# A change to a kernel

A Trainium2 kernel in raw Bass. Each change is traced through the code before it is run; then its result is given, and at the end why.

## The inputs

From the reference program:

~~~python
kernel_name = 'mk_flamingo_gated_d1_seqx_r2_793fd1'
~~~

The reference program's inputs, by name, type and shape:

~~~text
x: float32 [4, 1024, 1024]
ctx_1024: float32 [4, 1024, 512]
g_xattn: float32 [1]
g_ffn: float32 [1]
L0_xattn_in_proj_w: float32 [1024, 512]
L0_xattn_conv_w: float32 [1024, 4]
L0_xattn_conv_b: float32 [1024]
L0_xattn_x_proj_w: float32 [64, 1024]
L0_xattn_dt_proj_w: float32 [1024, 32]
L0_xattn_dt_proj_b: float32 [1024]
L0_xattn_A_log: float32 [1024, 16]
L0_xattn_D: float32 [1024]
L0_ffn_gate_w: float32 [32, 1024]
L0_ffn_gate_bias: float32 [32]
L0_ffn_w1: float32 [32, 1024, 512]
L0_ffn_w2: float32 [32, 512, 1024]
L0_ffn_w3: float32 [32, 1024, 512]
L0_ffn_shared_gate: float32 [1024, 1024]
L0_ffn_shared_up: float32 [1024, 1024]
L0_ffn_shared_down: float32 [1024, 1024]
~~~

## The kernel

This version passes the check below. Parts that the changes do not touch are left out, as marked.

~~~python
from contextlib import ExitStack
import concourse.bass as bass
from concourse import mybir
P = 128
B, L, DM = 4, 1024, 512
DI, NST, DR, DC = 1024, 16, 32, 4
H, F, FS = 1024, 512, 1024
NE, TOPK, NG, TG = 32, 4, 4, 2
CAP = 2 * (2 * 512 * TOPK // NE)
NT = B * L
SCALE, EPS = 2.0, 1e-5
ET = DI // P
KD = DM // P
KH = H // P
# ... lines 15 to 17 left out
HB = 512
NEWTON = 3
# ... lines 20 to 23 left out
TB = 32
NC = L // TB
# ... lines 26 to 33 left out
def after(eng, sem, value):
    if isinstance(value, int):
        if value > 0:
            eng.wait_ge(sem, value)
    else:
        assert value.min_val > 0
        eng.wait_ge(sem, value)
# ... lines 41 to 57 left out
class Steps:
    def __init__(self, eng, sem, per):
        self.eng, self.sem, self.per, self.n, self.turn = eng, sem, per, 0, 0
    def start(self, turn):
        self.turn, self.n = turn, 0
# ... lines 63 to 66 left out
    def then(self, ins, gate=None):
# ... lines 68 to 70 left out
        if gate is not None:
            self.eng.sem_inc(gate, 1)
def inverse_root(st, dve, y, var, tmp):
    st.then(dve.tensor_scalar(tmp[:, 0:1], var, EPS, None, ALU.add))
    st.then(dve.tensor_scalar(tmp[:, 1:2].bitcast(I32), tmp[:, 0:1].bitcast(I32), 1, None, ALU.arith_shift_right))
    st.then(dve.tensor_scalar(y.bitcast(I32), tmp[:, 1:2].bitcast(I32), -1.0, float(0x5F3759DF), ALU.mult, ALU.add))
    for _ in range(NEWTON):
        st.then(dve.scalar_tensor_tensor(out=tmp[:, 1:2], in0=y, scalar=y, in1=tmp[:, 0:1], op0=ALU.mult, op1=ALU.mult))
        st.then(dve.tensor_scalar(tmp[:, 1:2], tmp[:, 1:2], -0.5, 1.5, ALU.mult, ALU.add))
        st.then(dve.tensor_tensor(y, y, tmp[:, 1:2], ALU.mult))
def inverse_roots(st, dve, y, var, tmp):
    st.then(dve.tensor_scalar(tmp[:, 0, :], var, EPS, None, ALU.add))
    st.then(dve.tensor_scalar(tmp[:, 1, :].bitcast(I32), tmp[:, 0, :].bitcast(I32), 1, None, ALU.arith_shift_right))
    st.then(dve.tensor_scalar(y.bitcast(I32), tmp[:, 1, :].bitcast(I32), -1.0, float(0x5F3759DF), ALU.mult, ALU.add))
    for _ in range(NEWTON):
        st.then(dve.tensor_tensor(tmp[:, 1, :], y, y, ALU.mult))
        st.then(dve.tensor_tensor(tmp[:, 1, :], tmp[:, 1, :], tmp[:, 0, :], ALU.mult))
        st.then(dve.tensor_scalar(tmp[:, 1, :], tmp[:, 1, :], -0.5, 1.5, ALU.mult, ALU.add))
        st.then(dve.tensor_tensor(y, y, tmp[:, 1, :], ALU.mult))
def mamba_inputs(nc, io, dr):
# ... lines 91 to 101 stand in the diff
        a_neg = sb("a_neg", [P, ET, NST + 1])
        ident = sb("ident1", [P, P])
# ... lines 104 to 122 stand in the diff
        vT = psV[:].rearrange("p (t c) -> p t c", c=P)
        s_w = sem("p1_weights")
        s_first = sem("p1_first_operands")
        s_w2 = sem("p1_in_proj_rest")
        s_ctx = sem("p1_ctx_loaded")
        s_psx = sem("p1_in_projected")
        s_cv = sem("p1_conv_steps")
        s_conv = sem("p1_conv_done")
# ... lines 131 to 136 stand in the diff
        s_exp = sem("p1_exp_done")
        s_ln = sem("p1_ln_done")
        s_cs = sem("p1_correction_steps")
        s_cor = sem("p1_correction")
        s_lc = sem("p1_log1p")
        s_dl = sem("p1_delta")
        s_du = sem("p1_du")
        s_dutr = sem("p1_du_transposed")
        s_duhi = sem("p1_du_heads")
        s_dulo = sem("p1_du_rests")
        s_dust = [sem(f"p1_du_stored{i}") for i in range(2)]
        s_st = [sem(f"p1_delta_stored{i}") for i in range(SR)]
        s_ust = [sem(f"p1_u_stored{i}") for i in range(2 * ET)]
        s_xs = sem("p1_x_loaded_for_stats")
        s_bn = sem("p1_bn_stats")
        s_fence = sem("p1_dve_gate")
        s_mv = sem("p1_mean_and_variance")
        s_rt = sem("p1_root_steps")
        s_z = sem("p1_z_scales")
        s_xz = [sem(f"p1_xz_loaded{i}") for i in range(2)]
        s_sz = sem("p1_gate")
        s_sztr = sem("p1_gate_transposed")
        s_szev = sem("p1_gate_copied")
        s_szst = sem("p1_gate_stored")
        s_bttr = sem("p1_b_transposed")
        s_bthi = sem("p1_b_heads")
        s_btlo = sem("p1_b_rests")
        s_btst = sem("p1_b_stored")
        s_a = sem("p1_a")
        s_a2 = sem("p1_a2")
        s_ast = sem("p1_a_stored")
        block = ctx.enter_context(nc.Block())
        f32 = lambda ap: ap.bitcast(F32)
        def steps(body):
            for s in range(Q + DUT + 1):
                body(s)
        def on_tile(s, lag, do):
            if 0 <= s - lag < Q:
                do(s - lag)
        def passed(s, lag):
            return min(max(s - lag + 1, 0), Q)
        def batch_at(s, et):
            return s // ET - 1 if s % ET == et and 0 < s // ET <= B else None
        def u_at(q, start=0, size=L):
            return u[:, (q // ET) % 2, q % ET, start:start + size]
        def times_u(eng, q):
# ... lines 183 to 195 stand in the diff
                sp.dma_start(dst, src).then_inc(s_w, 16)
            sp.dma_start(ctxT[:, 0, :, HB:L], ctx_src[0][:, :, HB:L]).then_inc(s_ctx, 16)
            sp.dma_start(w_in[:, :, HB:DI], w_src[:, :, HB:DI]).then_inc(s_w2, 16)
            def x_tile(q):
                return io["x"][q // ET, (q % ET) * P:(q % ET + 1) * P, :]
            def load_stats(q):
                after(sp, s_bn, q)
                sp.dma_start(xs[:], x_tile(q)).then_inc(s_xs, 16)
            def load_z(q):
                after(sp, s_sztr, q - 1)
                sp.dma_start(xz[:, q % 2, :], x_tile(q)).then_inc(s_xz[q % 2], 16)
            def load_ctx(b):
                after(sp, s_psx, (b - 1) * ET)
                sp.dma_start(ctxT[:, b % 2], ctx_src[b]).then_inc(s_ctx, 16)
            def store_u(q):
                sp.wait_ge(s_u, q + 1)
                sp.dma_start(dr["u"][q], u_at(q)).then_inc(s_ust[q % (2 * ET)], 16)
            def store_c(b):
                sp.wait_ge(s_xd, b + 1)
                sp.dma_start(dr["c"][b], xd[DR + NST:DR + 2 * NST, :]).then_inc(s_cst, 16)
            def store_b(b):
                sp.wait_ge(s_bthi, b + 1)
                sp.wait_ge(s_btlo, b + 1)
                for c in range(4):
                    sp.dma_start(dr["bT"][b, c].rearrange("(t p) n -> p t n", p=P), f32(bT[:, c % 2])).then_inc(s_btst, 16)
            def store_delta(q):
                sp.wait_ge(s_dl, q + 1)
                sp.dma_start(dr["dl"][q], rbuf[:, q % SR, :]).then_inc(s_st[q % SR], 16)
            def store_gate(q):
                sp.wait_ge(s_szev, q + 1)
                sp.dma_start(dr["szT"][q], szT[:]).then_inc(s_szst, 16)
            def store_du(q):
                for part, ready in ((0, s_duhi), (1, s_dulo)):
                    sp.wait_ge(ready, q + 1)
                    sp.dma_start(dr["duT"][q, part].rearrange("(t p) e -> p t e", p=P), f32(duT[:, part]))\
                        .then_inc(s_dust[part], 16)
            def step(s):
                on_tile(s, 0, load_stats)
                on_tile(s, DUT, store_du)
                if s % ET == 1 and s // ET + 1 < B:
                    load_ctx(s // ET + 1)
                on_tile(s, XP, store_u)
                on_tile(s, LOG + 1, store_delta)
                b = batch_at(s, 3)
                if b is not None:
                    store_c(b)
                b = batch_at(s, 4)
                if b is not None:
                    store_b(b)
                on_tile(s, ZS - 1, load_z)
                on_tile(s, SZT, store_gate)
# ... lines 247 to 250 left out
            sp.wait_ge(s_cst, 16 * B)
            sp.wait_ge(s_btst, 64 * B)
            for s in s_ust:
                sp.wait_ge(s, 16 * B // 2)
            for s in s_st:
                sp.wait_ge(s, 16 * Q // SR)
            for s in (*s_dust, s_szst):
                sp.wait_ge(s, 16 * Q)
        @block.tensor
        def _(pe):
            pe.wait_ge(s_first, 32)
            def in_proj(q, hb):
                b, et = q // ET, q % ET
                if et == 0 and hb == 0 and b:
                    pe.wait_ge(s_ctx, b * 16 + 16)
                if q == 0 and hb == 1:
                    pe.wait_ge(s_ctx, 16)
                if q == HB // P and hb == 0:
                    pe.wait_ge(s_w2, 16)
                if hb == 0:
                    after(pe, s_conv, q - 1)
                for k in range(KD):
                    mm = pe.matmul(psX[q % 2][:, hb * HB:(hb + 1) * HB], w_in[:, k, et * P:(et + 1) * P],
                                   ctxT[:, b % 2, k, hb * HB:(hb + 1) * HB], start=(k == 0), stop=(k == KD - 1))
                if hb:
                    mm.then_inc(s_psx, 1)
# ... lines 277 to 340 stand in the diff
                after(act, s_btst, b * 64)
                act.activation(bT[:, 0], vT[:, :, 0:NST], ACT.Copy).then_inc(s_bthi, 1)
            def u_silu(q):
# ... lines 344 to 351 stand in the diff
            def gate_copy(q):
                act.wait_ge(s_sztr, q + 1)
                after(act, s_szst, q * 16)
                act.activation(szT[:], vT, ACT.Copy).then_inc(s_szev, 1)
# ... lines 356 to 368 stand in the diff
                    for e in (q - 1, q):
                        act.activation(ebuf[:, e % SR, :], ebuf[:, e % SR, :], ACT.Exp, scale=-1.0).then_inc(s_exp, 1)
                    act.wait_ge(s_exp, q + 1)
                    after(act, s_dl, q - SR + 1)
                    for e in (q - 1, q):
                        act.activation(lbuf[:, e % SR, :], ebuf[:, e % SR, :], ACT.Ln, bias=1.0).then_inc(s_ln, 1)
            def step(s):
                on_tile(s, DUT, du_head)
                on_tile(s, USILU, u_silu)
                on_tile(s, ZS, z_silu)
                b = batch_at(s, 2)
# ... lines 380 to 389 stand in the diff
            cv = Steps(dve, s_cv, DC - 1)
            cs = Steps(dve, s_cs, 1)
            rt = Steps(dve, s_rt, 3 + 4 * NEWTON)
            def gate_stats(q):
                dve.wait_ge(s_xs, q * 16 + 16)
                after(dve, s_mv, q)
                dve.bn_stats(stats[:, 0:6], xs[:, 0:HB])
# ... lines 397 to 413 stand in the diff
                after(dve, s_ust[q % (2 * ET)], (q // (2 * ET)) * 16)
                after(dve, s_du, q - 2 * ET + 1)
                cv.start(q)
                cv.then(dve.tensor_scalar(u_at(q), px[:, :], conv_w[:, et, DC - 1:DC], conv_b[:, et:et + 1],
                                          ALU.mult, ALU.add))
                for k in range(1, DC):
                    ins = dve.scalar_tensor_tensor(out=u_at(q, k, L - k), in0=px[:, 0:L - k],
                                                   scalar=conv_w[:, et, DC - 1 - k:DC - k], in1=u_at(q, k, L - k),
                                                   op0=ALU.mult, op1=ALU.add)
                    if k < DC - 1:
                        cv.then(ins)
                    else:
                        ins.then_inc(s_conv, 1)
                cv.end()
            def correction(q):
                cs.start(q)
                dve.wait_ge(s_exp, q + 1)
                dve.wait_ge(s_ln, q + 1)
                after(dve, s_cor, q)
                cs.then(dve.tensor_scalar(cbuf[:], ebuf[:, q % SR, :], 1.0, 1.0, ALU.add, ALU.subtract))
                dve.tensor_tensor(ebuf[:, q % SR, :], ebuf[:, q % SR, :], cbuf[:], ALU.subtract).then_inc(s_cor, 1)
# ... lines 435 to 441 stand in the diff
                dve.tensor_tensor(bT[:, 1], vT[:, :, 0:NST], f32(bT[:, 0]), ALU.subtract).then_inc(s_btlo, 1)
# ... lines 443 to 457 stand in the diff
            steps(step)
        @block.gpsimd
        def _(pool):
            def delta(q):
                e = q % SR
                pool.wait_ge(s_ln, q + 1)
# ... lines 464 to 469 stand in the diff
            steps(lambda s: on_tile(s, LOG, delta))
def selective_scan(nc, io, dr):
    with ExitStack() as ctx:
        sb = lambda name, shape, dt=F32: ctx.enter_context(nc.sbuf_tensor(name, shape, dt))
        sem = Semaphores(nc, ctx)
        NU = B * ET
        SETS = NU * NST
        PARTS = 4
        CP = NC // PARTS
        HR = 3
        AHEAD, BEHIND = 3, 6
        GATED, ADDED, SKIPPED = 1, 3, 8
        ident = sb("ident2", [P, P])
        skip = sb("skip", [P, P])
        gate = sb("gate2", [P, 1])
        m = sb("m", [P, NST // GN, NC, TB, GN], F32R)
        duT = sb("du_taps", [P, NC, P], F32R)
        c = sb("c", [P, NST, L])
        ad = sb("ad", [P, 2, NST + 1])
        dl = sb("dl", [P, 2, L])
        dbu = sb("dbu", [P, 2, GN, L])
        h = sb("h", [P, HR, L])
        aux = sb("aux", [P, ET, P])
        xl = sb("xl", [P, ET, P])
        da = [ctx.enter_context(nc.psum_tensor(f"da{i}", [P, L], F32)) for i in range(2)]
        psb = ctx.enter_context(nc.psum_tensor("psb", [P, CP, TB, GN], F32))
        psy = ctx.enter_context(nc.psum_tensor("psy", [P, ET, P], F32))
# ... lines 497 to 525 left out
        def _(sp):
# ... lines 527 to 530 left out
            def load_du(i, r):
                after(sp, s_mm, (i - 1) * NST + NST - PARTS + r + 1 if i else 0)
                for k in range(4):
                    sp.dma_start(f32(duT[k * TB:(k + 1) * TB, r * CP:(r + 1) * CP, :]),
                                 dr["duT"][i, k // 2].rearrange("(k p) e -> p k e", p=TB)[:, r * CP:(r + 1) * CP, :])\
                        .then_inc(s_du[r], 16)
            def load_m(b, g):
# ... lines 538 to 541 left out
                src = dr["bT"][b].rearrange("k (c t) n -> k c t n", t=TB)
                for t in range(TB):
                    sp.dma_start(f32(m[t::TB, g, :, t, :]), src[:, :, t, g * GN:(g + 1) * GN]).then_inc(s_m[g], 16)
# ... lines 545 to 547 left out
            def tile_of(ap, b, et):
                return ap[b].rearrange("(t p) (e c) -> e p t c", p=P, c=P)[et]
# ... lines 550 to 555 left out
            def load_x(i):
                after(sp, s_xst, i * 16)
                sp.dma_start(xl[:], tile_of(io["x"], i // ET, i % ET)).then_inc(s_xl, 16)
# ... lines 559 to 576 left out
            for i in range(NU):
                b = i // ET + 1
                turn = i % ET == ET - 1 and b < B
# ... lines 580 to 608 left out
        def _(act):
            act.dma_start(gate[:], io["g_x"].partition_broadcast(P)).then_inc(s_c, 16)
            act.dma_start(ident[:], io["ident"]).then_inc(s_c, 16)
            act.wait_ge(s_c, 32)
            act.activation(gate[:], gate[:], ACT.Tanh).then_inc(s_gate, 1)
            def copy_input(k):
# ... lines 615 to 619 left out
                act.activation(dbu[:, g % 2, :, r * CP * TB:(r + 1) * CP * TB],
                               psb[:].rearrange("p c t n -> p n (c t)"), ACT.Copy).then_inc(s_ev, 1)
            def unit(i, n, k):
# ... lines 623 to 627 left out
                if n == 2:
                    after(act, s_skip, i)
                    act.activation(skip[:], ident[:], ACT.Copy, scale=ad[:, i % 2, NST:NST + 1]).then_inc(s_sk, 1)
# ... lines 631 to 634 left out
        def _(dve):
            for g in (0, 2):
                dve.memset(f32(m[:, g]), 0.0).then_inc(s_zero[g], 1)
            def gate_tile(i):
                dve.wait_ge(s_szl, i * 16 + 16)
                dve.wait_ge(s_ys, i * NST + NST)
                dve.scalar_tensor_tensor(out=aux[:], in0=psy[:], scalar=gate[:, 0:1], in1=aux[:],
                                         op0=ALU.mult, op1=ALU.mult).then_inc(s_gated, 1)
            def unit(i, n, k):
# ... lines 644 to 646 left out
                dve.tensor_tensor_scan(h[:, k % HR, :], da[k % 2][:, :], dbu[:, (k // GN) % 2, k % GN, :], 0.0, ALU.mult,
                                       ALU.add).then_inc(s_scan, 1)
# ... lines 649 to 654 left out
        def _(pool):
            for g in (1, 3):
                pool.memset(f32(m[:, g]), 0.0).then_inc(s_zero[g], 1)
            def add_x(i):
                pool.wait_ge(s_gated, i + 1)
                pool.wait_ge(s_xl, i * 16 + 16)
                pool.tensor_tensor(xl[:], xl[:], aux[:], ALU.add).then_inc(s_x1, 1)
            def unit(i, n, k):
# ... lines 663 to 665 left out
                pool.tensor_tensor(h[:, k % HR, :], h[:, k % HR, :], c[:, n, :], ALU.mult).then_inc(s_hc, 1)
# ... lines 667 to 671 left out
        def _(pe):
            pe.wait_ge(s_c, 32)
            def multiply_b(k):
# ... lines 675 to 680 left out
                for j in range(CP):
                    mm = pe.matmul(psb[:, j], duT[:, r * CP + j, :], m[:, g, r * CP + j], start=True, stop=True)
                mm.then_inc(s_mm, 1)
            def add_state(k):
# ... lines 685 to 688 left out
                for t in range(ET):
                    mm = pe.matmul(psy[:, t, :], h[:, k % HR, t * P:(t + 1) * P], ident[:], is_transpose=True,
                                   start=(n == 0 and t % 4 == 0), stop=(n == NST - 1 and t % 4 == 3))
                mm.then_inc(s_ys, 1)
                if n == SKIPPED:
                    pe.wait_ge(s_sk, i + 1)
                    pe.wait_ge(s_ut, i * 16 + 16)
                    for t in range(ET):
                        mm = pe.matmul(psy[:, t, :], ut[:, t * P:(t + 1) * P], skip[:], start=False, stop=False)
                    mm.then_inc(s_skip, 1)
# ... lines 699 to 703 left out
def shared_pass(nc, io, dr, part, slots, weights, out=None):
    route = part == 0
    with ExitStack() as ctx:
        nm = lambda name: f"{name}_s{part}"
        sb = lambda name, shape, dt=F32: ctx.enter_context(nc.sbuf_tensor(nm(name), shape, dt))
        ps = lambda name, shape: ctx.enter_context(nc.psum_tensor(nm(name), shape, F32))
        named = Semaphores(nc, ctx)
        sem = lambda name: named(nm(name))
        EG = NE // NG
        KF = HB // P
        WN = KH * HB
        raw = sb("raw", [P, 2, WN])
        wsp = sb("wsp", [P, 3, 2, WN], F32R)
        ident = sb("ident", [P, P])
# ... lines 718 to 721 left out
        sg = sb("sg", [P, HB])
        hT = sb("hT", [P, 2, KF, P], F32R)
        ac = sb("ac", [P, 2, H])
        psG, psU = ps("psG", [P, HB]), ps("psU", [P, HB])
        psO, psX, psH = ps("psO", [P, H]), ps("psXT", [P, 2, 4, P]), ps("psH", [P, KF, P])
        if route:
            psR = ps("psR", [P, HB])
# ... lines 729 to 732 left out
            bias = sb("bias", [P, NE])
# ... lines 734 to 739 left out
            stats, mv, root, rstd = sb("stats", [P, 12]), sb("mv", [P, 2]), sb("root", [P, 2]), sb("rstd", [P, 1])
# ... lines 741 to 755 left out
        NC = 8 if route else 2
# ... lines 757 to 783 left out
        if out is not None:
# ... lines 785 to 791 left out
        def _(sp):
            consts = [(gate[:], io["g_f"].partition_broadcast(P)), (ident[:], io["ident"])]
            if route:
                consts += [(tri[:], io["tri"]), (iota[:], io["iota"].partition_broadcast(P)),
                           (lower[:].rearrange("p a b -> p (a b)"), io["lower"].partition_broadcast(P)),
                           (bias[:], io["gate_b"].partition_broadcast(P)), (tok[:], io["tok"]),
                           (gw[:], io["gate_w"].rearrange("(k p) e -> p k e", p=P))]
            for dst, src in consts:
                sp.dma_start(dst, src).then_inc(s_c, 16)
# ... lines 801 to 806 left out
            cols = slice(part * HB, (part + 1) * HB)
            for m, src in enumerate((io["w_sg"][:, cols], io["w_su"][:, cols], io["w_sd"][cols, :])):
                blocks = (KF if m == 2 else KH) // 2
                for half in range(2):
                    if m == 2:
                        sp.wait_ge(s_wlo, half + 1)
                    sp.dma_start(raw[:, m % 2, halves[half]].rearrange("p (k f) -> p k f", k=blocks),
                                 src.rearrange("(h k p) f -> h p k f", h=2, p=P)[half]).then_inc(s_raw[m % 2][half], 16)
# ... lines 815 to 837 left out
        if route:
            @block.gpsimd
            def _(pool):
# ... lines 841 to 846 left out
                def pair(j):
                    for par in range(2):
                        t, first, early, last = split(j, par)
                        if not (isinstance(j, int) and j == 0):
                            pool.wait_ge(s_sct[par], j * 16 * TOPK)
                            pool.tensor_tensor(tok[:, par:par + 1], tok[:, par:par + 1], step[:], ALU.add).then_inc(s_tok, 1)
# ... lines 853 to 881 left out
        def _(pe):
# ... lines 883 to 885 left out
            def x_transpose(t, par, j):
# ... lines 887 to 891 left out
                for k in range(KH):
                    mm = pe.transpose(psX[:, k // 4, k % 4, :], xn[:, par, k * P:(k + 1) * P], ident[:])
                mm.then_inc(s_xtr, 1)
            def product(dst, lhs, rhs, done):
                for n, (l, r) in enumerate(zip(lhs, rhs)):
                    pe.matmul(dst, l[0], r[0], start=(n == 0), stop=False)
                    pe.matmul(dst, l[0], r[1], start=False, stop=False)
                    mm = pe.matmul(dst, l[1], r[0], start=False, stop=(n == len(lhs) - 1))
                if done is not None:
                    mm.then_inc(done, 1)
            def up(dst, m, par, done):
                product(dst[:], [[xT[:, par, c, k, :] for c in range(2)] for k in range(KH)],
                        [[wsp[:, m, c, k * HB:(k + 1) * HB] for c in range(2)] for k in range(KH)], done)
            def down(t):
                pe.wait_ge(s_hlo, t + 1)
                after(pe, s_ac if route else s_half, t)
                for hb in range(H // HB):
                    product(psO[:, hb * HB:(hb + 1) * HB], [[hT[:, c, k, :] for c in range(2)] for k in range(KF)],
                            [[wsp[:, 2, c, k * H + hb * HB:k * H + (hb + 1) * HB] for c in range(2)] for k in range(KF)],
                            s_d if hb else None)
            def pair(j):
                for par in range(2):
# ... lines 914 to 919 left out
                    if route:
                        after(pe, s_posr, t)
                        for k in range(KH):
                            mm = pe.matmul(psR[:, 0:NE], xTf[:, par, k, :], gw[:, k, :], start=(k == 0), stop=(k == KH - 1))
                        mm.then_inc(s_lg, 1)
# ... lines 925 to 942 left out
            def h_transpose(t):
                pe.wait_ge(s_h, t + 1)
                after(pe, s_hlo, t)
                for k in range(KF):
                    mm = pe.transpose(psH[:, k, :], sg[:, k * P:(k + 1) * P], ident[:])
                mm.then_inc(s_htr, 1)
# ... lines 949 to 953 left out
        def _(act):
            act.wait_ge(s_c, 16 * NC)
            act.activation(gate[:], gate[:], ACT.Tanh).then_inc(s_tanh, 1)
            def x_head(t, par):
                act.wait_ge(s_xtr, t + 1)
                after(act, s_u, t - 1)
                for hb in range(2):
                    ks = slice(4 * hb, 4 * hb + 4)
                    act.activation(xT[:, par, 0, ks, :], psX[:, hb], ACT.Copy).then_inc(s_xhi, 1)
                    if route:
                        act.activation(xTf[:, par, ks, :], psX[:, hb], ACT.Copy).then_inc(s_xhi, 1)
# ... lines 965 to 981 left out
            def h_head(t):
                act.wait_ge(s_htr, t + 1)
                after(act, s_d, t)
                act.activation(hT[:, 0], psH[:], ACT.Copy).then_inc(s_hhi, 1)
            def scaled_out(t, j, par):
                act.wait_ge(s_d, t + 1)
                after(act, s_acst[par], j * 16)
                act.activation(ac[:, par, :], psO[:], ACT.Copy, scale=gate[:, 0:1]).then_inc(s_ac, 1)
            x_head(0, 0)
            for m in range(3):
                for half in range(2):
                    act.wait_ge(s_raw[m % 2][half], 16 * (m // 2 + 1))
                    act.activation(wsp[:, m, 0, halves[half]], raw[:, m % 2, halves[half]], ACT.Copy).then_inc(s_whi, 1)
# ... lines 995 to 1002 left out
        def _(dve):
            f32 = lambda ap: ap.bitcast(F32)
            XH = 4 if route else 2
            def x_rest(t, par):
                for hb in range(2):
                    ks = slice(4 * hb, 4 * hb + 4)
                    dve.wait_ge(s_xhi, XH * t + XH // 2 * (hb + 1))
                    dve.tensor_tensor(xT[:, par, 1, ks, :], psX[:, hb], f32(xT[:, par, 0, ks, :]), ALU.subtract)\
                        .then_inc(s_xlo, 1)
            def h_rest(t):
                dve.wait_ge(s_hhi, t + 1)
                dve.tensor_tensor(hT[:, 1], psH[:], f32(hT[:, 0]), ALU.subtract).then_inc(s_hlo, 1)
            def multiply(t):
                dve.wait_ge(s_sg, t + 1)
                dve.wait_ge(s_u, t + 1)
                dve.tensor_tensor(sg[:], sg[:], psU[:], ALU.mult).then_inc(s_h, 1)
            def finish(t, j, par):
                dve.wait_ge(s_acl[par], j * 32 + 32)
                dve.wait_ge(s_y[par], j * 16 * TOPK + 16 * TOPK)
                for k in range(TOPK):
                    if k:
                        dve.wait_ge(s_sum, t * SUMS + k)
                    dve.scalar_tensor_tensor(out=ac[:, par, :], in0=y[:, par, k, :], scalar=weights[:, bass.ds(t * TOPK + k, 1)],
                                             in1=ac[:, par, :], op0=ALU.mult, op1=ALU.add).then_inc(s_sum, 1)
                dve.wait_ge(s_d, t + 1)
                dve.scalar_tensor_tensor(out=x1t[:, par, :], in0=psO[:], scalar=gate[:, 0:1], in1=x1t[:, par, :],
                                         op0=ALU.mult, op1=ALU.add).then_inc(s_half, 1)
                dve.wait_ge(s_half, t + 1)
                dve.wait_ge(s_sum, t * SUMS + TOPK)
                dve.tensor_tensor(ac[:, par, :], ac[:, par, :], x1t[:, par, :], ALU.add).then_inc(s_sum, 1)
# ... lines 1033 to 1037 left out
            def norm(t, j, par):
# ... lines 1039 to 1041 left out
                dve.bn_stats(stats[:, 0:6], xt[:, par, 0:HB])
                ln.then(dve.bn_stats(stats[:, 6:12], xt[:, par, HB:H]), s_fence)
                ln.then(dve.bn_aggr(mv[:], stats[:]))
                inverse_root(ln, dve, rstd[:], mv[:, 1:2], root)
                after(dve, s_xtr, t - 1)
                after(dve, s_xnst[par], j * 16)
                dve.tensor_scalar(xn[:, par, :], xt[:, par, :], mv[:, 0:1], rstd[:], ALU.subtract,
                                  ALU.mult).then_inc(s_xn, 1)
                ln.end()
            def choose(t):
# ... lines 1052 to 1054 left out
                st.then(dve.tensor_scalar(scores[:], th[:], 0.5, 0.5, ALU.mult, ALU.add))
                st.then(dve.tensor_tensor(scf, scores[:], bias[:], ALU.add), s_fence)
# ... lines 1057 to 1059 left out
                st.then(dve.tensor_tensor(gs[:], gm[:, :, 0], gm[:, :, 1], ALU.add))
# ... lines 1061 to 1064 left out
                st.then(dve.tensor_tensor(eq[:], eq[:], lower[:], ALU.mult))
                st.then(dve.tensor_tensor(gt[:], gt[:], eq[:], ALU.add))
                st.then(dve.tensor_reduce(rank[:], gt[:], AX, ALU.add))
                st.then(dve.tensor_scalar(rank[:], rank[:], float(TG), None, ALU.is_lt))
                st.then(dve.tensor_tensor(sc[:], sc[:], rank[:].unsqueeze(2).to_broadcast([P, NG, EG]), ALU.mult), s_fence)
# ... lines 1070 to 1075 left out
                dve.tensor_reduce(mask[:], oh[:].rearrange("p k e -> p e k"), AX, ALU.add).then_inc(s_mask, 1)
                st.then(dve.tensor_tensor(ow[:], oh[:], scores[:].unsqueeze(1).to_broadcast([P, TOPK, NE]), ALU.mult))
                st.then(dve.tensor_reduce(w4[:], ow[:], AX, ALU.add))
                st.then(dve.tensor_reduce(ws[:, 0:1], w4[:], AX, ALU.add))
                st.then(dve.tensor_scalar(ws[:, 0:1], ws[:, 0:1], 1e-20, None, ALU.add))
                st.then(dve.reciprocal(ws[:, 1:2], ws[:, 0:1]))
                st.then(dve.tensor_scalar(w4[:], w4[:], ws[:, 1:2], gate2[:, 0:1], ALU.mult, ALU.mult))
                assert st.n == CHOICE
            def queue(t, j, par):
                st.resume(t, CHOICE)
                dve.wait_ge(s_pos, t + 1)
                dve.tensor_tensor(ow[:], oh[:], psR[:, NE:2 * NE].unsqueeze(1).to_broadcast([P, TOPK, NE]),
                                  ALU.mult).then_inc(s_posr, 1)
                dve.wait_ge(s_mask, t + 1)
                dve.wait_ge(s_posr, t + 1)
                dve.tensor_tensor(run[:], run[:], mask[:], ALU.add).then_inc(s_run, 1)
                dve.wait_ge(s_run, t + 1)
                st.then(dve.tensor_reduce(pos[:], ow[:], AX, ALU.add))
                st.then(dve.tensor_scalar(over[:], pos[:], float(CAP), float(DROPPED), ALU.is_ge, ALU.mult))
                st.then(dve.scalar_tensor_tensor(out=sf[:], in0=idx[:], scalar=float(CAP), in1=pos[:], op0=ALU.mult,
                                                 op1=ALU.add))
                st.then(dve.tensor_tensor(sf[:], sf[:], over[:], ALU.add))
                after(dve, s_sct[par], j * 16 * TOPK)
                dve.tensor_copy(si[:, par, :], sf[:]).then_inc(s_slot, 1)
                dve.scalar_tensor_tensor(out=weights[:, bass.ds(t * TOPK, TOPK)], in0=pos[:], scalar=float(CAP), in1=w4[:],
                                         op0=ALU.is_lt, op1=ALU.mult)
# ... lines 1102 to 1119 left out
            if route:
                dve.wait_ge(s_init, 1)
                dve.tensor_scalar(gate2[:], gate[:], SCALE, None, ALU.mult)
                norm(0, 0, 0)
            x_rest(0, 0)
            for m in range(3):
                for half in range(2):
                    dve.wait_ge(s_whi, 2 * m + half + 1)
                    dve.tensor_tensor(wsp[:, m, 1, halves[half]], raw[:, m % 2, halves[half]],
                                      f32(wsp[:, m, 0, halves[half]]), ALU.subtract).then_inc(s_wlo, 1)
# ... lines 1130 to 1137 left out
def experts(nc, io, dr):
    with ExitStack() as ctx:
        sb = lambda name, shape, dt=F32: ctx.enter_context(nc.sbuf_tensor(name, shape, dt))
        ps = lambda name, shape: ctx.enter_context(nc.psum_tensor(name, shape, F32))
        sem = Semaphores(nc, ctx)
        KF = F // P
# ... lines 1144 to 1147 left out
        ident = sb("ident4", [P, P])
# ... lines 1149 to 1156 left out
        psO = [ps(f"psO4{t}", [P, HB]) for t in range(2)]
# ... lines 1158 to 1181 left out
        def rounds(e):
            last = isinstance(e, int) and e == NE - 1
            kept = [r for r in ROUNDS if r[0] == "h" or not last]
            return [(kind, t, hb, HEAD + e * NR + n, n % 2) for n, (kind, t, hb) in enumerate(kept)]
# ... lines 1186 to 1191 left out
        def _(sp):
# ... lines 1193 to 1195 left out
            def load_matrix(e, j, x, m):
                c = (3 * x + m) % 2
                after(sp, s_wlo, 3 * e + m - 1)
                src = (io["w1"], io["w3"], io["w2"])[m][e]
                sp.dma_start(raw[:, c, :].rearrange("p (k f) -> p k f", k=KF if m == 2 else KH),
                             src.rearrange("(k p) f -> p k f", p=P)).then_inc(s_raw[c], 16)
# ... lines 1202 to 1204 left out
            sp.dma_start(ident[:], io["ident"]).then_inc(s_c, 16)
# ... lines 1206 to 1250 left out
        def _(pe):
            pe.wait_ge(s_c, 16)
            def transpose_round(kind, t, hb, n, bank, e):
# ... lines 1254 to 1258 left out
                src = sg[:, t, :] if kind == "h" else xg[:, t, hb * HB:(hb + 1) * HB]
                for k in range(4):
                    mm = pe.transpose(psT[bank][:, k, :], src[:, k * P:(k + 1) * P], ident[:])
                mm.then_inc(s_tr, 1)
            def product(dst, lhs, rhs, done):
                for n, (l, r) in enumerate(zip(lhs, rhs)):
                    pe.matmul(dst, l[0], r[0], start=(n == 0), stop=False)
                    pe.matmul(dst, l[0], r[1], start=False, stop=False)
                    mm = pe.matmul(dst, l[1], r[0], start=False, stop=(n == len(lhs) - 1))
                mm.then_inc(done, 1)
            def weights_of(x, m, k, c0):
                slot = (3 * x + m) % WR
                width = H if m == 2 else F
                return [wsp[:, slot, part, k * width + c0:k * width + c0 + HB] for part in range(2)]
            def expert(e, j, x):
                for m, dst, done, read in ((0, psG, s_g, s_sg), (1, psU, s_u, s_h)):
                    pe.wait_ge(s_wlo, 3 * e + m + 1)
                    for t in range(TPE):
# ... lines 1277 to 1280 left out
                        product(dst[t][:], [[xT[:, t, part, k, :] for part in range(2)] for k in range(KH)],
                                [weights_of(x, m, k, 0) for k in range(KH)], done)
                for kind, t, hb, n, bank in rounds(e):
                    transpose_round(kind, t, hb, n, bank, e if kind == "h" else e + 1)
                pe.wait_ge(s_wlo, 3 * e + 3)
                rest = {(kind, t): n for kind, t, hb, n, bank in rounds(e)}
                for t in range(TPE):
                    pe.wait_ge(s_tlo, rest["h", t] + 1)
                    for hb in range(2):
                        after(pe, (s_oa, s_ob)[hb], TPE * e + t)
                        product(psO[hb][:], [[hT[:, t, part, k, :] for part in range(2)] for k in range(KF)],
                                [weights_of(x, 2, k, hb * HB) for k in range(KF)], s_d)
# ... lines 1293 to 1295 left out
        def splits(eng, e, step):
            for kind, t, hb, n, bank in rounds(e):
                dst = hT[:, t, :, :, :] if kind == "h" else xT[:, t, :, 4 * hb:4 * hb + 4, :]
                step(kind, t, n, bank, dst, e)
        @block.scalar
        def _(act):
            def head(kind, t, n, bank, dst, e):
# ... lines 1303 to 1305 left out
                elif e is not None:
                    act.wait_ge(s_u, TPE * e + TPE)
                act.activation(dst[:, 0], psT[bank][:], ACT.Copy).then_inc(s_thi, 1)
            def matrix_head(e, j, x, m):
# ... lines 1310 to 1315 left out
                act.activation(wsp[:, slot, 0, :], raw[:, c, :], ACT.Copy).then_inc(s_whi, 1)
            def out_half(e, t):
                act.wait_ge(s_d, 4 * e + 2 * t + 1)
                after(act, s_obst[t], e * 16)
                act.activation(ob[:, t, 0:HB], psO[0][:], ACT.Copy).then_inc(s_oa, 1)
# ... lines 1321 to 1344 left out
        def _(dve):
            def rest(kind, t, n, bank, dst, e):
                dve.wait_ge(s_thi, n + 1)
                dve.tensor_tensor(dst[:, 1], psT[bank][:], f32(dst[:, 0]), ALU.subtract).then_inc(s_tlo, 1)
            def matrix_rest(e, j, x, m):
                c, slot = (3 * x + m) % 2, (3 * x + m) % WR
                dve.wait_ge(s_whi, 3 * e + m + 1)
                dve.tensor_tensor(wsp[:, slot, 1, :], raw[:, c, :], f32(wsp[:, slot, 0, :]), ALU.subtract).then_inc(s_wlo, 1)
            def out_half(e, t):
                dve.wait_ge(s_d, 4 * e + 2 * t + 2)
                after(dve, s_obst[t], e * 16)
                dve.tensor_copy(ob[:, t, HB:H], psO[1][:]).then_inc(s_ob, 1)
            def expert(e, j, x):
# ... lines 1358 to 1362 left out
                for t in range(TPE):
                    dve.wait_ge(s_sg, TPE * e + t + 1)
                    dve.wait_ge(s_u, TPE * e + t + 1)
                    dve.tensor_tensor(sg[:, t, :], sg[:, t, :], psU[t][:], ALU.mult).then_inc(s_h, 1)
# ... lines 1367 to 1376 left out
def program(nc, io, out):
    assert FS == 2 * HB
    dt = lambda name, shape, t=F32: nc.dram_tensor(name, shape, t, kind="Internal").ap()
    dr = {k: dt("scratch_" + k, s) for k, s in dict(
        a=(ET, P, NST + 1), x1=(B, L, H), u=(B * ET, P, L), dl=(B * ET, P, L), szT=(B * ET, P, ET, P),
# ... lines 1382 to 1391 left out
def kernel(x, ctx_1024, g_xattn, g_ffn, L0_xattn_in_proj_w, L0_xattn_conv_w, L0_xattn_conv_b, L0_xattn_x_proj_w,
# ... lines 1393 to 1399 left out
    arrays = dict(
# ... lines 1401 to 1404 left out
        ident=np.eye(P, dtype=np.float32), tri=np.triu(np.ones((P, P), np.float32), 1),
# ... lines 1406 to 1410 left out
    io = {k: nc.dram_tensor("in_" + k, a.shape, mybir.dt.from_np(a.dtype), kind="ExternalInput").ap()
# ... lines 1412 to 1416 left out
~~~

## The check

Each version is built for the chip and then run in the instruction-level simulator with its race detector on. The run must end, and the outputs must be finite and agree with the reference within bounds. A version can fail by a data race, a semaphore race, a deadlock, NaN or inf, wrong values, a read of memory that it has not written, or a refusal by the build. The simulator fills memory that was never written with NaN and refuses most reads of bytes that still belong to an earlier tile.

## Change 1, to the kernel above

~~~diff
--- before.py
+++ after.py
@@ -91,11 +91,11 @@
     with ExitStack() as ctx:
         sb = lambda name, shape, dt=F32: ctx.enter_context(nc.sbuf_tensor(name, shape, dt))
         sem = Semaphores(nc, ctx)
-        Q, SR = B * ET, 4
-        USILU, XP, ZS, SZT, DT, LOG, DUT = 1, 2, ET, ET + 1, ET + 2, ET + 4, ET + 6
+        Q, SR, ZG = B * ET, 4, 4
+        USILU, XP, ZS, SZT, DT, LOG, DUT = 1, 2, ZG, ZG + 1, ET + 2, ET + 4, ET + 6
         w_in = sb("w_in", [P, KD, DI])
         w_x = sb("w_x", [P, ET, DR + 2 * NST])
-        w_dt = sb("w_dt", [DR, DI])
+        w_dts = sb("w_dt_split", [P, DI], F32R)
         conv_w = sb("conv_w", [P, ET, DC])
         conv_b = sb("conv_b", [P, ET])
         dt_b = sb("dt_b", [P, ET])
@@ -104,19 +104,21 @@
         ctxT = sb("ctxT", [P, 2, KD, L])
         u = sb("u", [P, 2, ET, L])
         xd = sb("xd", [DR + 2 * NST, L])
+        xds = sb("xd_split", [P, L], F32R)
         ebuf = sb("ebuf", [P, SR, L])
         rbuf = sb("rbuf", [P, SR, L])
         lbuf = sb("lbuf", [P, SR, L])
         cbuf = sb("cbuf", [P, L])
+        w_dt = cbuf[:, 0:DI]
         xs = sb("xs", [P, L])
         xz = sb("xz", [P, 2, L])
         szT = sb("szT", [P, ET, P])
         duT = sb("duT", [P, 2, ET, P], F32R)
         bT = sb("bT", [P, 2, ET, NST], F32R)
         stats = sb("stats", [P, 12])
-        mv = sb("mv", [P, ET, 2])
-        rstd = sb("rstd", [P, 2, 2, ET])
-        root = sb("root", [P, 2, ET])
+        mv = sb("mv", [P, ZG, 2])
+        rstd = sb("rstd", [P, 2, 2, ZG])
+        root = sb("root", [P, 2, ZG])
         psX = [ctx.enter_context(nc.psum_tensor(f"psX{i}", [P, L], F32)) for i in range(2)]
         psV = ctx.enter_context(nc.psum_tensor("psV", [P, L], F32))
         psD = ctx.enter_context(nc.psum_tensor("psD", [DR + 2 * NST, L], F32))
@@ -131,6 +133,11 @@
         s_u = sem("p1_u_ready")
         s_xp = sem("p1_xproj_done")
         s_xd = sem("p1_xd_ready")
+        s_xdhi = sem("p1_xd_heads")
+        s_xdlo = sem("p1_xd_rests")
+        s_wdhi = sem("p1_dt_weight_heads")
+        s_wdlo = sem("p1_dt_weight_rests")
+        s_relu = sem("p1_relu_done")
         s_cst = sem("p1_c_stored")
         s_dt = sem("p1_step_sizes")
         s_abs = sem("p1_abs_done")
@@ -183,13 +190,20 @@
             eng.wait_ge(s_dl, q + 1)
             eng.tensor_tensor(ebuf[:, q % SR, :], rbuf[:, q % SR, :], u_at(q), ALU.mult).then_inc(s_du, 1)
         tail = lambda q: q >= Q - LOG
+        late = lambda q: q >= Q - ET
+        def du_bank(q):
+            bank = psX[q % 2] if q + DUT >= Q else psV
+            return bank[:].rearrange("p (t c) -> p t c", c=P)
+        def b_before(s):
+            return min(max((s - 4) // ET, 0), B)
         @block.sync
         def _(sp):
             w_src = io["w_in"].rearrange("(k p) e -> p k e", p=P)
             ctx_src = io["ctxT"].rearrange("b (k p) l -> b p k l", p=P)
             sp.dma_start(w_in[:, :, 0:HB], w_src[:, :, 0:HB]).then_inc(s_first, 16)
             sp.dma_start(ctxT[:, 0, :, 0:HB], ctx_src[0][:, :, 0:HB]).then_inc(s_first, 16)
-            for dst, src in ((w_x[:], io["w_x"].rearrange("(t p) k -> p t k", p=P)), (w_dt[:], io["w_dt"]),
+            for dst, src in ((w_x[:], io["w_x"].rearrange("(t p) k -> p t k", p=P)),
+                             *((w_dt[k * DR:(k + 1) * DR], io["w_dt"]) for k in range(P // DR)),
                              (conv_w[:], io["conv_w"].rearrange("(t p) k -> p t k", p=P)),
                              (conv_b[:], io["conv_b"]), (dt_b[:], io["dt_b"]),
                              (a_neg[:], io["a_log_d"].rearrange("(t p) k -> p t k", p=P)), (ident[:], io["ident"])):
@@ -277,64 +291,87 @@
             def dt_proj(q):
                 et = q % ET
                 if et == 0:
-                    pe.wait_ge(s_xd, q // ET + 1)
-                after(pe, s_duhi, passed(q + DT, DUT))
-                after(pe, s_dulo, passed(q + DT, DUT))
+                    pe.wait_ge(s_xdhi, 2 * (q // ET + 1))
+                    pe.wait_ge(s_xdlo, 2 * (q // ET + 1))
+                if q == 0:
+                    pe.wait_ge(s_wdlo, 2)
+                after(pe, s_duhi, min(passed(q + DT, DUT), Q - DUT))
+                after(pe, s_dulo, min(passed(q + DT, DUT), Q - DUT))
                 after(pe, s_szev, passed(q + DT - 1, SZT))
+                after(pe, s_bthi, b_before(q + DT))
+                after(pe, s_btlo, b_before(q + DT))
+                after(pe, s_abs, q)
+                after(pe, s_relu, q - (Q - ET))
                 for hb in range(2):
-                    mm = pe.matmul(psV[:, hb * HB:(hb + 1) * HB], w_dt[:, et * P:(et + 1) * P],
-                                   xd[0:DR, hb * HB:(hb + 1) * HB], start=True, stop=True)
+                    mm = pe.matmul(psV[:, hb * HB:(hb + 1) * HB], w_dts[:, et * P:(et + 1) * P],
+                                   xds[:, hb * HB:(hb + 1) * HB], start=True, stop=True)
                 mm.then_inc(s_dt, 1)
             def x_proj(q):
                 pe.wait_ge(s_u, q + 1)
                 if q % ET == 0:
                     after(pe, s_xd, q // ET)
+                    after(pe, s_xdlo, 2 * (q // ET))
                 for hb in range(2):
                     mm = pe.matmul(psD[:, hb * HB:(hb + 1) * HB], w_x[:, q % ET, :], u_at(q, hb * HB, HB),
                                    start=(q % ET == 0), stop=(q % ET == ET - 1))
                 mm.then_inc(s_xp, 1)
             def gate_transpose(q):
                 pe.wait_ge(s_sz, q + 1)
+                after(pe, s_szev, q)
                 after(pe, s_abs, passed(q + SZT, DT))
-                after(pe, s_bthi, (q + SZT - 3) // ET)
-                after(pe, s_btlo, (q + SZT - 3) // ET)
+                after(pe, s_relu, passed(q + SZT, DT) - (Q - ET))
+                after(pe, s_bthi, b_before(q + SZT))
+                after(pe, s_btlo, b_before(q + SZT))
                 for t in range(ET):
                     mm = pe.transpose(vT[:, t, :], xz[:, q % 2, t * P:(t + 1) * P], ident[:])
                 mm.then_inc(s_sztr, 1)
             def b_transpose(b):
                 pe.wait_ge(s_xd, b + 1)
+                after(pe, s_szev, passed((b + 1) * ET + 3, SZT))
                 after(pe, s_abs, passed((b + 1) * ET + 3, DT))
+                after(pe, s_relu, passed((b + 1) * ET + 3, DT) - (Q - ET))
                 for t in range(ET):
                     mm = pe.transpose(vT[:, t, 0:NST], xd[DR:DR + NST, t * P:(t + 1) * P], ident[DR:DR + NST, DR:DR + NST])
                 mm.then_inc(s_bttr, 1)
             def du_transpose(q):
                 pe.wait_ge(s_du, q + 1)
-                after(pe, s_szev, passed(q + DUT - 1, SZT))
-                after(pe, s_abs, passed(q + DUT - 1, DT))
+                if q + DUT < Q:
+                    after(pe, s_szev, passed(q + DUT - 1, SZT))
+                    after(pe, s_abs, passed(q + DUT - 1, DT))
+                    after(pe, s_bthi, b_before(q + DUT))
+                    after(pe, s_btlo, b_before(q + DUT))
+                else:
+                    pe.wait_ge(s_conv, Q)
+                    pe.wait_ge(s_duhi, q - 1)
+                    pe.wait_ge(s_dulo, q - 1)
                 for t in range(ET):
-                    mm = pe.transpose(vT[:, t, :], ebuf[:, q % SR, t * P:(t + 1) * P], ident[:])
+                    mm = pe.transpose(du_bank(q)[:, t, :], ebuf[:, q % SR, t * P:(t + 1) * P], ident[:])
                 mm.then_inc(s_dutr, 1)
             def step(s):
                 if s == 1:
-                    pe.wait_ge(s_w, 16 * 7)
+                    pe.wait_ge(s_w, 16 * 10)
                 on_tile(s, DUT, du_transpose)
                 on_tile(s, 0, lambda q: in_proj(q, 0))
                 on_tile(s, DT, dt_proj)
                 on_tile(s, 0, lambda q: in_proj(q, 1))
+                on_tile(s, SZT, gate_transpose)
+                on_tile(s, XP, x_proj)
                 b = batch_at(s, 3)
                 if b is not None:
                     b_transpose(b)
-                on_tile(s, SZT, gate_transpose)
-                on_tile(s, XP, x_proj)
             steps(step)
         @block.scalar
         def _(act):
-            act.wait_ge(s_w, 16 * 7)
+            act.wait_ge(s_w, 16 * 10)
+            act.activation(w_dts[:], w_dt, ACT.Copy).then_inc(s_wdhi, 1)
             act.activation(a_neg[:, :, 0:NST], a_neg[:, :, 0:NST], ACT.Exp).then_inc(s_a, 1)
             def low_rank(b):
                 act.wait_ge(s_xp, b * ET + ET)
                 after(act, s_cst, b * 16)
                 after(act, s_bttr, b)
+                after(act, s_dt, b * ET)
+                for k in range(2):
+                    act.activation(xds[k * DR:(k + 1) * DR, :], psD[0:DR, :], ACT.Copy).then_inc(s_xdhi, 1)
                 act.activation(xd[:, :], psD[:, :], ACT.Copy).then_inc(s_xd, 1)
             def b_head(b):
                 act.wait_ge(s_bttr, b + 1)
@@ -344,8 +381,8 @@
                 act.wait_ge(s_conv, q + 1)
                 act.activation(u_at(q), u_at(q), ACT.Silu).then_inc(s_u, 1)
             def z_silu(q):
-                et, par = q % ET, (q // ET) % 2
-                act.wait_ge(s_z, q // ET + 1)
+                et, par = q % ZG, (q // ZG) % 2
+                act.wait_ge(s_z, q // ZG + 1)
                 act.wait_ge(s_xz[q % 2], (q // 2) * 16 + 16)
                 act.activation(xz[:, q % 2, :], xz[:, q % 2, :], ACT.Silu, bias=rstd[:, par, 1, et:et + 1],
                                scale=rstd[:, par, 0, et:et + 1]).then_inc(s_sz, 1)
@@ -356,13 +393,17 @@
             def du_head(q):
                 act.wait_ge(s_dutr, q + 1)
                 after(act, s_dust[0], q * 16)
-                act.activation(duT[:, 0], vT, ACT.Copy).then_inc(s_duhi, 1)
+                after(act, s_dulo, q)
+                act.activation(duT[:, 0], du_bank(q), ACT.Copy).then_inc(s_duhi, 1)
             def softplus(q):
                 et = q % ET
                 act.wait_ge(s_dt, q + 1)
                 after(act, s_st[q % SR], (q // SR) * 16)
                 after(act, s_dutr, q - SR + 1)
-                act.activation(rbuf[:, q % SR, :], psV[:, :], ACT.Relu, bias=dt_b[:, et:et + 1])
+                if not late(q):
+                    act.activation(rbuf[:, q % SR, :], psV[:, :], ACT.Relu, bias=dt_b[:, et:et + 1])
+                else:
+                    act.wait_ge(s_relu, q + 1 - (Q - ET))
                 act.activation(ebuf[:, q % SR, :], psV[:, :], ACT.Abs, bias=dt_b[:, et:et + 1]).then_inc(s_abs, 1)
                 if q % 2:
                     act.wait_ge(s_abs, q + 1)
@@ -380,10 +421,10 @@
                 if b is not None:
                     low_rank(b)
                 on_tile(s, DT, softplus)
+                on_tile(s, SZT, gate_copy)
                 b = batch_at(s, 3)
                 if b is not None:
                     b_head(b)
-                on_tile(s, SZT, gate_copy)
             steps(step)
         @block.vector
         def _(dve):
@@ -397,17 +438,17 @@
                 dve.bn_stats(stats[:, 6:12], xs[:, HB:L]).then_inc(s_bn, 1)
                 dve.wait_ge(s_bn, q + 1)
                 dve.sem_inc(s_fence, 1)
-                if q % ET == 0:
-                    after(dve, s_z, q // ET)
-                dve.bn_aggr(mv[:, q % ET, :], stats[:, :]).then_inc(s_mv, 1)
-            def gate_scales(b):
-                rt.start(b)
-                dve.wait_ge(s_mv, b * ET + ET)
-                after(dve, s_sz, (b - 1) * ET)
-                inverse_roots(rt, dve, rstd[:, b % 2, 0, :], mv[:, :, 1], root)
+                if q % ZG == 0:
+                    after(dve, s_z, q // ZG)
+                dve.bn_aggr(mv[:, q % ZG, :], stats[:, :]).then_inc(s_mv, 1)
+            def gate_scales(g):
+                rt.start(g)
+                dve.wait_ge(s_mv, g * ZG + ZG)
+                after(dve, s_sz, (g - 1) * ZG)
+                inverse_roots(rt, dve, rstd[:, g % 2, 0, :], mv[:, :, 1], root)
                 rt.end()
-                dve.scalar_tensor_tensor(out=rstd[:, b % 2, 1, :], in0=mv[:, :, 0], scalar=-1.0,
-                                         in1=rstd[:, b % 2, 0, :], op0=ALU.mult, op1=ALU.mult).then_inc(s_z, 1)
+                dve.scalar_tensor_tensor(out=rstd[:, g % 2, 1, :], in0=mv[:, :, 0], scalar=-1.0,
+                                         in1=rstd[:, g % 2, 0, :], op0=ALU.mult, op1=ALU.mult).then_inc(s_z, 1)
             def convolve(q):
                 et, px = q % ET, psX[q % 2]
                 dve.wait_ge(s_psx, q + 1)
@@ -435,7 +476,17 @@
             def du_rest(q):
                 dve.wait_ge(s_duhi, q + 1)
                 after(dve, s_dust[1], q * 16)
-                dve.tensor_tensor(duT[:, 1], vT, f32(duT[:, 0]), ALU.subtract).then_inc(s_dulo, 1)
+                dve.tensor_tensor(duT[:, 1], du_bank(q), f32(duT[:, 0]), ALU.subtract).then_inc(s_dulo, 1)
+            def relu(q):
+                dve.wait_ge(s_dt, q + 1)
+                after(dve, s_st[q % SR], (q // SR) * 16)
+                dve.tensor_scalar(rbuf[:, q % SR, :], psV[:, :], dt_b[:, q % ET:q % ET + 1], 0.0, ALU.add,
+                                  ALU.max).then_inc(s_relu, 1)
+            def xd_rest(b):
+                dve.wait_ge(s_xd, b + 1)
+                for k in range(2):
+                    dve.tensor_tensor(xds[(2 + k) * DR:(3 + k) * DR, :], psD[0:DR, :], f32(xds[0:DR, :]),
+                                      ALU.subtract).then_inc(s_xdlo, 1)
             def b_rest(b):
                 dve.wait_ge(s_bthi, b + 1)
                 after(dve, s_btst, b * 64)
@@ -443,15 +494,23 @@
             def step(s):
                 on_tile(s, DUT, du_rest)
                 on_tile(s, 0, gate_stats)
-                if s % ET == ET - 1 and s < Q:
-                    gate_scales(s // ET)
+                if s % ZG == ZG - 1 and s < Q:
+                    gate_scales(s // ZG)
                 if s == 0:
                     dve.wait_ge(s_a, 1)
                     dve.tensor_scalar(a_neg[:, :, 0:NST], a_neg[:, :, 0:NST], -1.0, None, ALU.mult).then_inc(s_a2, 1)
-                    dve.wait_ge(s_w, 16 * 7)
+                    dve.wait_ge(s_w, 16 * 10)
+                    dve.wait_ge(s_wdhi, 1)
+                    for k in (1, 3):
+                        dve.tensor_tensor(w_dts[k * DR:(k + 1) * DR], w_dt[k * DR:(k + 1) * DR],
+                                          f32(w_dts[k * DR:(k + 1) * DR]), ALU.subtract).then_inc(s_wdlo, 1)
+                b = batch_at(s, 2)
+                if b is not None:
+                    xd_rest(b)
                 on_tile(s, LOG, correction)
                 on_tile(s, LOG + 1, lambda q: times_u(dve, q) if tail(q) else None)
                 on_tile(s, 0, convolve)
+                on_tile(s, DT, lambda q: relu(q) if late(q) else None)
                 b = batch_at(s, 3)
                 if b is not None:
                     b_rest(b)
@@ -464,6 +523,7 @@
                 pool.wait_ge(s_cor, q + 1)
                 pool.tensor_tensor(lbuf[:, e, :], lbuf[:, e, :], ebuf[:, e, :], ALU.add).then_inc(s_lc, 1)
                 pool.wait_ge(s_lc, q + 1)
+                after(pool, s_relu, q + 1 - (Q - ET))
                 pool.tensor_tensor(rbuf[:, e, :], rbuf[:, e, :], lbuf[:, e, :], ALU.add).then_inc(s_dl, 1)
                 if not tail(q):
                     times_u(pool, q)
~~~

### Trace

1. Hunks, in order.
 - Constants: `ZG = 4`, ZS 8→4, SZT 9→5; the 32-row `w_dt` becomes `w_dts` [128, 1024] F32R.
 - Buffers: `xds` added, `w_dt` now aliases `cbuf`; `mv`, `rstd`, `root` shrink to ZG.
 - Semaphores: `s_xdhi`, `s_xdlo`, `s_wdhi`, `s_wdlo`, `s_relu`.
 - Helpers `late`, `du_bank`, `b_before`; four DMAs of `io["w_dt"]`.
 - PE: new psV gates, K=128 `dt_proj`, du transposes into psX at the tail, b_transpose moved last.
 - ACT: weight heads, `xds` heads, ZG indexing, a `s_dulo` wait, late Relu removed, gate_copy before b_head.
 - DVE: ZG scales, `relu`, `xd_rest`, weight rests.
 - Pool: one `s_relu` wait.

2. Space, bytes per partition. w_in 16384, w_x 2048, w_dts 4096, conv_w 128, conv_b 32, dt_b 32, a_neg 544, ident 512: 23776. ctxT 32768 and u 65536 give 122080. xd and xds 8192: 130272. ebuf, rbuf, lbuf 49152: 179424. cbuf, xs 8192: 187616. xz 8192, szT 4096, duT 8192, bT 1024: 209120. stats 48, mv 32, rstd 64, root 32: 209296. The Trainium skill gives about 208 KiB usable, 212992. About 3.6 KiB remain. PSUM: psX, psV, psD at 4 KiB each, four in all, 16 KiB as before.

3. Does the weight load count agree? w_x 1, w_dt P // DR = 4, conv_w, conv_b, dt_b, a_neg, ident 5: ten. All three waits use 16 * 10.

4. Is the split right? ACT writes heads to all 128 rows of `w_dts`; DVE replaces row groups 1 and 3 by `w_dt - head`, reading and writing the same rows. `xds` groups 0, 1 hold heads, groups 2, 3 rests. Row group products: hi·hi, lo_w·hi_x, hi_w·lo_x, lo_w·lo_x. The sum is the full product. Both matmul operands are F32R, written as F32R by ACT and DVE. The two SBUF inputs of each weight rest start in the same quadrant; xd_rest has one PSUM and one SBUF input, both from partition 0. The output partitions 64 and 96 are quadrant starts.

5. Can `correction(0)` overwrite `w_dt` in `cbuf` too soon? It runs at DVE step 12 and waits `s_ln`, which follows softplus and dt_proj(0); dt_proj(0) has `pe.wait_ge(s_wdlo, 2)`. Those increments follow the DVE reads, and DVE waited `s_wdhi` for ACT's read. Ordered.

6. Who owns psV? PE order in step s: du(s-14), dt(s-10), gate(s-5), then b at s = 11, 19, 27, 35.
 - Step 10: dt_proj(0) waits szev ≥ passed(9,5) = 5, so gates 0..4 are copied.
 - Step 11: gate(6) waits abs ≥ passed(11,10) = 2; b_transpose(0) waits szev ≥ 7 and abs ≥ 2.
 - Step 12: dt_proj(2) has b_before(12) = 1, so it waits for both b readers.
 - Step 20: du(6) waits szev ≥ 15, abs ≥ 10 and b_before = 2; dt(10) waits duhi, dulo ≥ 7; gate(15) waits abs ≥ 11.
 - Step 35: gate(30) waits abs ≥ 26, relu ≥ 2; b_transpose(3) waits szev ≥ 31. Step 36: b_before = 4.
 - Step 41: dt(31) waits abs ≥ 31, relu ≥ 7.
Every writer waits for each engine that reads the preceding contents.

7. du in psX: q = 18 first, step 32. in_proj(31) was issued at step 31 and `pe.wait_ge(s_conv, Q)` covers convolution reads. For q ≥ 20, duhi and dulo ≥ q-1 cover tile q-2 in the same pair of banks. Tile 17 is the last in psV, and the cap Q - DUT = 18 counts exactly tiles 0..17. Reads of the other psX tensor are in other banks, so no collision.

8. Could du_head overwrite `duT[:, 0]` while du_rest reads it, now that psV no longer serialises them? The new `after(act, s_dulo, q)` requires du_rest(q-1) finished.

9. psD and xds. low_rank(b) runs at step 8b+10. It waits `s_dt` ≥ 8b before replacing xds. xd_rest waits `s_xd`, the last of three ACT instructions; the Trainium skill states that ScalarE is strict FIFO, so both heads precede it. x_proj of the next batch waits xd ≥ b+1 and xdlo ≥ 2(b+1) before its start matmul. ACT and DVE reads of psD are serialised by s_xd.

10. Does step 10 deadlock? PE dt_proj(0) waits xdlo ≥ 2. DVE xd_rest sits before correction and convolve, and needs ACT low_rank, which needs x_proj(7) from PE step 9, u_silu(9) from the step 9 convolution, and z_silu(6), whose scales are group 1 from DVE step 7. Nothing there needs PE after dt_proj. At step 18 du_head(4) needs du_transpose(4), issued first on PE. No cycle.

11. Late Relu. relu(24), step 34, writes rbuf slot 0, last used by tile 20. The store is covered by s_st[0] ≥ 96 (tiles 0, 4, …, 20). times_u(20) ran on DVE at step 33, as 20 ≥ Q - LOG; du_rest(20) earlier in step 34 also chains through duhi, dutr and du back to it. ACT's Abs waits `s_relu` ≥ 1, so the two never read psV together. Pool's delta(24) waits s_relu ≥ 1 before rbuf.

12. Does ACT waiting for relu form a cycle? DVE step 34 before relu needs du_head(20), which is ahead of softplus on ACT, and exp/ln ≥ 23 from softplus(23), step 33. At step 35 b_rest(3) comes after relu(25), and b_head(3) comes after softplus(25). All advance.

13. ZG indexing. gate_scales(g) at step 4g+3 waits mv ≥ 4g+4 and sz ≥ 4(g-1), freeing the rstd parity of g-2. bn_aggr at q%4==0 waits z ≥ q//4 before overwriting mv. z_silu(q) at step q+4 uses group q//4, finished no later than step q+3. load_z(q) at SP step q+3 waits sztr ≥ q-1 for its xz slot, and store_gate(s-5) needs only ACT step s. For the last group, g = 7 ends at step 31 and z_silu(31) is at step 35.

14. Weighing: no fault was found. The riskiest new access is du_transpose into psX at the tail, closed by `pe.wait_ge(s_conv, Q)` and the q-1 waits; next is the cbuf alias, closed by the s_wdhi and s_wdlo chain. The left-out lines of Steps and Semaphores stay unread. The forecast is that this version passes.

Verdict before the run: it passes the check (chance of passing: 85 in 100).

### Result

The version passed the check. It also gave the right result on a Trainium2 chip.

## Why change 1 passed

A near version failed with a data race:

~~~text
PsumBankConflict: PSUM bank conflict (core 0): DVE READ(psV) and the earlier Activation READ(psV) both use PSUM bank 4, partitions 0-31, and nothing orders them: the earlier instruction is Activation instruction #227 and engine DVE is only synchronized with Activation instructions through #226.
Prior Instruction I-2638 : ACT Activation wait:S[p1_du_transposed]>=21 out=[dt.float32@ebuf_set:[[4096, 128], [1, 1024]]] in=[dt.float32@psV_set:[[1024, 128], [1, 1024]], dt.float32@dt_b_set:[[8, 128], [1, 1]], 1, 0] func=ActivationFunctionType.Abs  update:S[p1_abs_done]++1
[cut]
~~~

From that version to this one:

~~~diff
--- before.py
+++ after.py
@@ -403,4 +403,6 @@
                 if not late(q):
                     act.activation(rbuf[:, q % SR, :], psV[:, :], ACT.Relu, bias=dt_b[:, et:et + 1])
+                else:
+                    act.wait_ge(s_relu, q + 1 - (Q - ET))
                 act.activation(ebuf[:, q % SR, :], psV[:, :], ACT.Abs, bias=dt_b[:, et:et + 1]).then_inc(s_abs, 1)
                 if q % 2:
~~~

The riskiest place is psV in the last eight tiles. There the Relu moves to DVE, so two engines read the same result: DVE in `relu(q)` and ACT in the Abs of `softplus(q)`. Both wait for `s_dt`, which only says that the matmul is done and does not order them against each other.

The passing line is `act.wait_ge(s_relu, q + 1 - (Q - ET))`. The near version lacks exactly this line and its `else:`. Its message names two reads: ACT's Abs, with `S[p1_du_transposed]>=21`, and a DVE read of psV in bank 4. Since `q - SR + 1` is 21, the tile is 24, the first late one. The DVE instruction is not printed; `relu(24)` is likely.

The rule comes from the Trainium skill's PSUM page and the message alike: two engines may not touch one bank and 32-partition quadrant together, reads against reads included. Earlier tiles kept Relu and Abs both on ACT, in one queue. With the line, Abs starts only after `.then_inc(s_relu, 1)` for that tile. DVE's path to `relu(q)` does not need that Abs, so no cycle forms. Before the next overwrite of psV, PE waits on `s_abs` and `s_relu`.

The trace in hindsight. Step 11 decided it: "ACT's Abs waits `s_relu` ≥ 1, so the two never read psV together". The near run confirms that this wait carries the ordering. Step 12 rightly showed that the wait makes no cycle. Step 14 ranked the psX tail and the cbuf alias as riskier, while the near fault sat at the `s_relu` wait.

Recounted: 209296 bytes, ten loads, tile 24 at step 34, `s_st` at 96 and the step 41 counts all agree. The pass settles the doubts on space and deadlock, and the stated chip run gave the right result. The left-out lines of `Steps` and `Semaphores` were set aside, not guessed.

To carry over. When one of two operations that read the same PSUM tile moves to another engine, check that a semaphore orders the two reads, because a shared wait on the producing matmul does not. Check also that every later writer of that bank waits for both readers.
